# A change to a kernel

A Trainium2 kernel in raw Bass. Each change is traced through the code before it is run; then its result is given, and at the end why.

## The inputs

From the reference program:

~~~python
kernel_name = 'mk_seq_postln_d1_jaxref_r8_39c5bf'
~~~

The reference program's inputs, by name, type and shape:

~~~text
L0_attn_x: float32 [16, 256, 128]
L0_attn_Wg: float32 [128, 128]
L0_attn_bg: float32 [128]
L0_attn_Wv: float32 [128, 128]
L0_attn_bv: float32 [128]
L0_attn_Wo: float32 [128, 128]
L0_attn_bo: float32 [128]
L0_ffn_w_gate: float32 [352, 128]
L0_ffn_w_up: float32 [352, 128]
L0_ffn_w_down: float32 [128, 352]
~~~

## The kernel

This version passes the check below. Parts that the changes do not touch are left out, as marked.

~~~python
from contextlib import ExitStack
import concourse.bass as bass
from concourse import mybir
F32 = mybir.dt.float32
BF16 = mybir.dt.bfloat16
F16 = mybir.dt.float16
I32 = mybir.dt.int32
ALU = mybir.AluOpType
ACT = mybir.ActivationFunctionType
AX = mybir.AxisListType
P = 128
B, T, D = 16, 256, 128
NT = T // P
H = 16
HD = D // H
I = 352
QB = 16
XB = D // QB
HB = I // QB
KC = [(0, 128), (128, 128), (256, 96)]
PAIRS = H // 2
OW = HD + 1
VP = 32
HP = 3 * P
GROUPS = H // 4
GVR, YR, PR = 5, 4, 3
SCW = 384
ROUND = 1.5 * 2.0 ** 22
MASKED = -60000.0
KG = 32
ZS = 256.0
NUDGE = 1.0 + 2.0 ** -22
UNNUDGE = 1.0 - 2.0 ** -22
STEP, STEP_OFF = 2.0 ** 22, -4.0
LN_EPS = 1e-5
N2_LOW, N2_HIGH = 0.25, 1e30
FIRST, LAST = -3, B + 4
BATCH_STEPS = ("x^T psum", "x^T", "gv psum", "g", "v", "g*g", "|g|^2", "|g|")
HEAD_STEPS = ("gene", "norm", "value", "gene^T psum", "gene^T", "norm^T", "dot psum", "norms + 1e-8",
# ... lines 40 to 43 left out
TAIL_STEPS = ("attention^T psum", "attention^T", "projection psum", "x + projection", "y",
# ... lines 45 to 51 left out
BATCH_N, HEAD_N = len(BATCH_STEPS), len(HEAD_STEPS)
ALL_N = BATCH_N + H * HEAD_N + len(TAIL_STEPS)
def before(step, b, hd=None):
    if hd is not None:
        return b * ALL_N + 1 + hd * HEAD_N + (BATCH_N + HEAD_STEPS.index(step))
    if step in BATCH_STEPS:
        return b * ALL_N + 1 + BATCH_STEPS.index(step)
    return b * ALL_N + 1 + (BATCH_N + H * HEAD_N + TAIL_STEPS.index(step))
def need(eng, sem, n):
    if isinstance(n, int) and n <= 0:
        return
    eng.wait_ge(sem, n)
def layer(nc, x, x_turned, wgvT, WoT, bg, bv, bo, w_gate, w_up, w_down, out):
    with ExitStack() as ctx:
        def sb(name, shape, dt=F32):
            return ctx.enter_context(nc.sbuf_tensor(name, shape, dt))
        def ps(name, shape, dt=F32):
            return ctx.enter_context(nc.psum_tensor(name, shape, dt))
        def sem(name):
            return ctx.enter_context(nc.semaphore(name))
# ... lines 72 to 79 left out
        off = sb("off", [P, 1])
# ... lines 81 to 83 left out
        bias = sb("bias", [P, 2 * D])
# ... lines 85 to 91 left out
        WQ = 6 * P + I
# ... lines 93 to 109 left out
        gh = sb("gh", [P, NT * H, HD])
        A16 = sb("A16", [P, NT * H, 4, HD], F16)
        Bf = sb("Bf", [P, NT * H, HD])
        B16 = sb("B16", [P, NT * H, 4, HD], F16)
# ... lines 114 to 120 left out
        AT = sb("AT", [P, 2, 4, T], F16)
        BT = sb("BT", [P, 2, 4, T], F16)
        Pm = sb("Pm", [P, PR, 4, SCW])
        OTs = sb("OTs", [P, 2, T])
        orec = sb("orec", [P, NT * H])
        attn = sb("attn", [P, NT * H, HD])
# ... lines 127 to 130 left out
        mv1 = sb("mv1", [P, NT, 2])
        ve1 = sb("ve1", [P, NT])
        rstd1 = sb("rstd1", [P, NT])
        nm1 = sb("nm1", [P, NT])
        nb1 = sb("nb1", [P, NT])
        xmax = sb("xmax", [P, NT * XB])
        xs = sb("xs", [P, NT * XB])
        xr = sb("xr", [P, NT * XB])
        xn = sb("xn", [P, NT * D])
        xu = sb("xu", [P, NT * D])
# ... lines 141 to 161 left out
        S = ps("S", [P, 3, 512])
        OT = ps("OT", [P, 512])
        WA = ps("WA", [P, 512])
        WB = ps("WB", [P, 512])
        WC = ps("WC", [P, 512])
        WD = ps("WD", [P, 512])
# ... lines 168 to 183 left out
        s_gh = sem("s_gh")
        s_Ahi = sem("s_Ahi")
        s_Alo = sem("s_Alo")
        s_win = sem("s_win")
        s_fit = sem("s_fit")
        s_sum = sem("s_sum")
        s_Bhi = sem("s_Bhi")
        s_Blo = sem("s_Blo")
        s_A = sem("s_A")
        s_B = sem("s_B")
# ... lines 194 to 200 left out
        s_ob = sem("s_ob")
        s_on = sem("s_on")
        s_attn = sem("s_attn")
        s_aT = sem("s_aT")
        s_xac = sem("s_xac")
        s_wo = sem("s_wo")
        s_ln1 = sem("s_ln1")
        s_rs1 = sem("s_rs1")
        s_y1 = sem("s_y1")
        s_yo = sem("s_yo")
        s_xq = sem("s_xq")
# ... lines 212 to 215 left out
        s_h = sem("s_h")
        s_hs = sem("s_hs")
        s_hrn = sem("s_hrn")
        s_xu = sem("s_xu")
        s_hu = sem("s_hu")
        s_off = sem("s_off")
        s_hn = sem("s_hn")
# ... lines 223 to 277 left out
        def flag_set(eng):
            eng.wait_ge(s_flag, 1)
            return eng.value_load(flag[0:1, 0:1], min_val=0, max_val=1) == 1
        xv = x.rearrange("b (n p) d -> b p n d", p=P)
        ov = out.rearrange("b (n p) d -> b p n d", p=P)
        def settle(eng):
            eng.nop(nofuse=True)
        def live(x):
            return 0 <= x < B
        def b3(ap, q=QB):
            return ap.rearrange("p (b q) -> p b q", q=q)
        def bc(ap, n):
            return ap.rearrange("p (b a) -> p b a", a=1).to_broadcast([P, ap.shape[-1], n])
        def after_last(eng, *uses):
            for x, s_read, n in uses:
                if live(x):
                    eng.wait_ge(s_read, n)
                    return
        def gate_up_at(x, k):
            if k == 1 and x >= B - 3:
                return S[:, 0, 0:I], S[:, 1, 0:I]
            return WC[:, 0:I], WD[:, 0:I]
        def h_done(x):
            return NT * x + (2 if x < B - 3 else 1)
        def copied(t):
            return t if t <= B else t + 1
        def twice(t):
            return t[:, :, :].rearrange("p q (r d) -> p q r d", r=1).to_broadcast([P, NT * H, 2, HD])
# ... lines 306 to 345 left out
        def _(pool):
# ... lines 347 to 356 left out
            def band(m, fill):
                for k, sign in ((0, 1), (1, -1), (2, 1)):
                    blk = m[:, k * P:(k + 1) * P]
                    pool.affine_select(out=blk, in_=blk, compare_op=ALU.is_ge, fill=fill, base=0,
                                       pattern=[[sign, P]], channel_multiplier=-sign).then_inc(c_pool, 1)
# ... lines 362 to 376 left out
            def values_rest():
                pool.memset(gv[:, 2:GVR, :, H - 1:2 * H, OW:VP], 0.0).then_inc(c_pool, 1)
            def bias_rows():
                pool.wait_ge(c_dve, 2)
                pool.tensor_copy(biasp[:, :], bias[:, :]).then_inc(c_pool, 1)
                pool.wait_ge(c_pool, 24)
                pool.tensor_copy(bias16[0:1, :], biasp[0:1, :]).then_inc(c_pool, 1)
                pool.tensor_tensor(biasr[:, :], bias[:, :], biasp[:, :], ALU.subtract).then_inc(c_pool, 1)
                pool.wait_ge(c_pool, 26)
                pool.tensor_copy(biasp[:, :], biasr[:, :]).then_inc(c_pool, 1)
                pool.wait_ge(c_pool, 27)
                pool.tensor_copy(bias16[32:33, :], biasp[32:33, :]).then_inc(c_pool, 1)
                pool.wait_ge(c_pool, 28)
                pool.tensor_tensor(biasr[:, :], biasr[:, :], biasp[:, :], ALU.subtract).then_inc(c_pool, 1)
                pool.wait_ge(c_pool, 29)
                pool.tensor_copy(bias16[64:65, :], biasr[64:65, :]).then_inc(c_pool, 1)
                pool.wait_ge(c_pool, 30)
            def newton(x, steps):
                y0 = rn[:, :]
                pool.wait_ge(s_n2, 3 * x + 3)
                sd = seed[:, :].bitcast(F32)
                for k in steps:
                    src = sd if k == 0 else y0
                    if k:
                        pool.wait_ge(s_rn, 12 * x + 4 * k)
                    else:
                        need(pool, s_gh, x)
                    pool.tensor_tensor(nt0[:, :], src, src, ALU.mult).then_inc(s_rn, 1)
                    pool.wait_ge(s_rn, 12 * x + 4 * k + 1)
                    pool.tensor_tensor(nt0[:, :], nt0[:, :], n2[:, x, :], ALU.mult).then_inc(s_rn, 1)
                    pool.wait_ge(s_rn, 12 * x + 4 * k + 2)
                    settle(pool)
                    pool.tensor_scalar(nt0[:, :], nt0[:, :], -0.5, 1.5, ALU.mult, ALU.add).then_inc(s_rn, 1)
                    pool.wait_ge(s_rn, 12 * x + 4 * k + 3)
                    pool.tensor_tensor(y0, nt0[:, :], src, ALU.mult).then_inc(s_rn, 1)
            def h_over_scale(x, k):
                if k == 0:
                    pool.wait_ge(s_hs, 3 * x + 3)
                    need(pool, s_hn, NT * x)
                    pool.tensor_scalar(hrn[:, :, :].rearrange("p n b -> p (n b)"), hr[:, :], -UNNUDGE, 1.0,
                                       ALU.mult, ALU.mult).then_inc(s_hrn, 1)
                pool.wait_ge(s_hrn, x + 1)
                need(pool, s_hr, 2 * (NT * (x - 1) + k) + 2)
                pool.tensor_tensor(b3(hn[:, k]), b3(h[:, k]), bc(hrn[:, k], QB), ALU.mult).then_inc(s_hn, 1)
            def h_times_scale(x, k):
                pool.wait_ge(s_hr, 2 * (NT * x + k) + 2)
                need(pool, s_hqT, NT * (x - 1) + k + 1)
                pool.tensor_tensor(b3(hq[:, k, 0:I]), b3(hm[:, k]), bc(hs[:, k], QB), ALU.mult).then_inc(s_hq, 1)
            def rstd(x, mv, ve, r, nm, nb, s_in, n_in, s_out):
                pool.wait_ge(s_in, n_in)
                settle(pool)
                pool.tensor_scalar(ve[:, :], mv[:, :, 1], 1.0, LN_EPS, ALU.mult, ALU.add).then_inc(s_out, 1)
                pool.tensor_scalar(nm[:, :], mv[:, :, 0], -1.0, 1.0, ALU.mult, ALU.mult).then_inc(s_out, 1)
                pool.wait_ge(s_out, 4 * x + 1)
                pool.tensor_tensor(r[:, :], ve[:, :], mhalf[:, 0:NT], ALU.pow).then_inc(s_out, 1)
                pool.wait_ge(s_out, 4 * x + 3)
                pool.tensor_tensor(nb[:, :], nm[:, :], r[:, :], ALU.mult).then_inc(s_out, 1)
            for t in range(FIRST, LAST + 1):
                if live(t + 2):
                    newton(t + 2, (0, 1, 2) if t < 0 else (0,))
                if live(t - 2) and t != B + 1:
                    rstd(t - 2, mv1, ve1, rstd1, nm1, nb1, s_ln1, 5 * (t - 2) + 5, s_rs1)
                if live(t + 1):
                    pool.wait_ge(s_fit, 8 * (t + 1) + 8)
                    need(pool, s_B, t + 1)
                    pool.tensor_copy(B16[:, :, 0:3:2, :], twice(Bf)).then_inc(s_Bhi, 1)
                if live(t + 2) and t >= 0:
                    newton(t + 2, (1, 2))
                if live(t - 3):
                    h_over_scale(t - 3, 0)
                if live(t + 2):
                    pool.wait_ge(s_gh, t + 3)
                    need(pool, s_A, t + 2)
                    pool.tensor_copy(A16[:, :, 0:2, :], twice(gh)).then_inc(s_Ahi, 1)
                if t == -2:
                    values_rest()
                if t == -1:
                    bias_rows()
                if live(t - 3):
                    h_over_scale(t - 3, 1)
                    h_times_scale(t - 3, 0)
                if t == B:
                    rstd(B - 1, mv1, ve1, rstd1, nm1, nb1, s_ln1, 5 * B, s_rs1)
# ... lines 460 to 478 left out
        def _(act):
            def exps(x, p):
                if not live(x):
                    return
                group = GROUPS * x + p // 2
                need(act, s_pv, group - PR + 1)
                for k in range(2):
                    hd = 2 * p + k
                    act.wait_ge(s_sc, H * x + hd + 1)
                    act.activation(Pm[:, group % PR, hd % 4, :], S[:, (H * x + hd) % 3, 0:SCW],
                                   ACT.Exp, scale=1.0 / ZS).then_inc(s_exp, 1)
            def ln_apply(yy, r, nb, dst, s_done):
                for k in range(NT):
                    act.activation(dst[:, k, :], yy[:, k, :], ACT.Identity, bias=nb[:, k:k + 1],
                                   scale=r[:, k:k + 1]).then_inc(s_done, 1)
            def values_out(x, half):
                act.wait_ge(s_pv, GROUPS * x + 2 * half + 2)
                need(act, s_ob, x)
                act.activation(OTs[:, half, :], OT[:, 0:T], ACT.Copy).then_inc(s_ot, 1)
            def step_of_x(x):
                if x == 0:
                    act.wait_ge(s_off, 1)
                act.wait_ge(s_xq, 7 * x + 4)
                act.activation(xu[:, :], xn[:, :], ACT.Abs, bias=off[:, :], scale=STEP).then_inc(s_xu, 1)
            def step_of_h(x, k):
                act.wait_ge(s_hn, NT * x + k + 1)
                act.activation(hu[:, k], hn[:, k], ACT.Abs, bias=off[:, :], scale=STEP).then_inc(s_hu, 1)
            def apply_1(t):
                act.wait_ge(s_rs1, 4 * (t - 2) + 4)
                need(act, s_ln2, 5 * (t - 2 - YR) + 1)
                need(act, s_xq, 7 * (t - 2 - YR) + 4)
                ln_apply(y, rstd1, nb1, y1[:, (t - 2) % YR], s_y1)
            def tanh(x, k):
                act.wait_ge(s_gu, NT * x + k + 1)
                need(act, s_hh, NT * x + k - 1)
                act.activation(th[:, k, :], gate_up_at(x, k)[0], ACT.Tanh, scale=0.5).then_inc(s_th, 1)
            for t in range(FIRST, LAST + 1):
                if t > 0:
                    exps(t, 0)
                if t == B + 1:
                    apply_1(t)
                if live(t - 3):
                    tanh(t - 3, 1)
                if t == B + 1:
                    step_of_x(t - 2)
                if t > 0:
                    exps(t, 1)
                if live(t - 1):
# ... lines 527 to 537 left out
                        act.wait_ge(s_hqT, NT * (t - 4) + k + 1)
                        need(act, s_dn, t - 4)
                        act.activation(hqT[:, k, :], bank[:, 0:HP], ACT.Copy).then_inc(s_hqTc, 1)
                if live(t - 3):
                    step_of_h(t - 3, 0)
                if live(t - 2) and t != B + 1:
                    step_of_x(t - 2)
                exps(t, 4)
                if live(t + 1):
                    act.wait_ge(s_B, t + 2)
                    act.activation(BT[:, (t + 1) % 2].rearrange("p c t -> p (c t)"), WB16, ACT.Copy).then_inc(s_BT, 1)
                if live(t - 3):
                    step_of_h(t - 3, 1)
                exps(t, 5)
                if t == B:
                    act.wait_ge(s_aT, t)
                    need(act, s_wo, t - 1)
                    act.activation(xaT[:, 0:T], WC[:, 0:T], ACT.Copy).then_inc(s_xac, 1)
# ... lines 556 to 558 left out
                elif live(t - 1) or live(t - 2):
                    c0, c1 = 0 if live(t - 1) else T, 2 * T if live(t - 2) else T
                    if live(t - 1):
                        act.wait_ge(s_aT, t)
                    if live(t - 2):
                        act.wait_ge(s_xqT, t - 1)
                    need(act, s_wo, min(t - 1, B))
                    need(act, s_gu, NT * (min(t - 3, B - 1) + 1))
                    act.activation(xaT[:, c0:c1], WC[:, c0:c1], ACT.Copy).then_inc(s_xac, 1)
                if live(t):
                    values_out(t, 0)
                exps(t, 6)
                if t == -1:
                    act.wait_ge(s_far, 3 * (P // KG - 1))
                    exps(0, 0)
                if live(t + 3):
# ... lines 575 to 581 left out
                    need(act, s_pv, GROUPS * (x - GVR + 1))
                    act.activation(gv[:, x % GVR, :, :, 0:HD].rearrange("p n h d -> p (n h) d"),
                                   WA[:, :].rearrange("p (q d) -> p q d", d=HD), ACT.Copy).then_inc(s_gvc, 1)
                if live(t - 2):
                    tanh(t - 2, 0)
                exps(t, 7)
                if t == -1:
# ... lines 589 to 593 left out
            with act.If(flag_set(act)):
                with act.Fori(0, B) as b:
                    with act.Fori(0, H) as hd:
                        for k, (q0, q1) in enumerate(((0, P), (P, SCW))):
                            act.wait_ge(r_step, before("exp %d" % k, b, hd))
                            settle(act)
                            act.activation(r_p[:, q0:q1], r_c[:, q0:q1], ACT.Exp,
                                           scale=r_fit[:, k:k + 1]).then_inc(r_step, 1)
                    for k in range(NT):
                        act.wait_ge(r_step, before("tanh %d" % k, b))
# ... lines 604 to 606 left out
        def _(pe):
            def biases():
                pe.wait_ge(ld_b, 16 * 3)
                pe.wait_ge(c_dve, 1)
                pe.matmul(WC[:, 0:D], onesf[0:1, :], bgrow[:, :], start=True, stop=True)
                pe.matmul(WC[:, D:2 * D], bvrep[:, :], woT[:, :], start=True, stop=False)
                pe.matmul(WC[:, D:2 * D], onesf[0:1, :], borow[:, :], start=False, stop=True).then_inc(c_pe, 1)
            def turn_gate_up_weights():
                pe.wait_ge(c_dve, 11)
                for n, bank in ((0, WC), (1, WD)):
                    for c, (k0, kn) in enumerate(KC):
                        src = wf[0:kn, (3 * n + c) * P:(3 * n + c + 1) * P]
                        i = pe.transpose(bank[:, k0:k0 + kn], src, identf[0:kn, 0:kn])
                i.then_inc(c_pe, 1)
            def turn_down_weights():
                pe.wait_ge(c_dve, 13)
                for c, (k0, kn) in enumerate(KC):
                    i = pe.transpose(WD[0:kn, c * P:(c + 1) * P], wf[:, 6 * P + k0:6 * P + k0 + kn], identf[:, :])
                i.then_inc(c_pe, 1)
# ... lines 626 to 668 left out
            def values_back(x):
                after_last(pe, (x + 2, s_fit, 8 * (x + 2) + 5))
                after_last(pe, (x + 3, s_gvc, x + 4))
                need(pe, s_attn, x)
                pe.wait_ge(s_ot, 2 * x + 2)
                for n in range(NT):
                    for half in range(2):
                        o = (n * H + 8 * half) * OW
                        i = pe.matmul(WA[:, o:o + 8 * OW], OTs[:, half, n * P:(n + 1) * P],
                                      pick[:, :, :, :].rearrange("p c g e -> p (c g e)"), start=True, stop=True)
                i.then_inc(s_ob, 1)
            def project(t):
                after_last(pe, (t + 2, s_fit, 8 * (t + 2) + 1), (t + 1, s_BT, t + 2),
                           (t - 2, s_ln1, 5 * (t - 2) + 1))
                pe.wait_ge(s_xac, t)
                for k in range(NT):
                    pe.matmul(WB[:, k * D:(k + 1) * D], xaT[:, k * P:(k + 1) * P], woT[:, :],
                              start=(k == 0), stop=False)
                pe.matmul(WB[:, 0:T].rearrange("p (n d) -> p n d", n=NT), ones16[:, :],
                          bias16[:, D:2 * D].rearrange("p (a d) -> p a d", a=1).to_broadcast([P, NT, D]),
                          start=False, stop=True).then_inc(s_wo, 1)
            def gate_up(x, k, g, u):
                lhs = xaT[:, T + k * P:T + (k + 1) * P]
                pe.matmul(g, lhs, wguT[:, 0:I], start=True, stop=True)
                pe.matmul(u, lhs, wguT[:, I:2 * I], start=True, stop=True).then_inc(s_gu, 1)
            def turn16(src, s_done):
                for c in range(4):
                    for n in range(NT):
                        i = pe.transpose(WB16[:, c * T + n * P:c * T + (n + 1) * P], src[:, n * H + 4 * c:n * H + 4 * c + 4].rearrange("p h r d -> p (h r d)"),
                                         ident16[:, :])
                i.then_inc(s_done, 1)
            for t in range(FIRST, LAST + 1):
# ... lines 701 to 753 left out
                if live(t - 1):
                    after_last(pe, *wc_last)
                    pe.wait_ge(s_attn, t)
                    for k in range(NT):
                        i = pe.transpose(WC[:, k * P:(k + 1) * P],
                                         attn[:, k * H:(k + 1) * H, :].rearrange("p h d -> p (h d)"), identf[:, :])
                    i.then_inc(s_aT, 1)
                if t == B:
                    project(t)
                if live(t - 2):
                    after_last(pe, *wc_last)
                    pe.wait_ge(s_xq, 7 * (t - 2) + 7)
                    for k in range(NT):
                        i = pe.transpose(WC[:, T + k * P:T + (k + 1) * P], xm[:, k * D:(k + 1) * D], identf[:, :])
                    i.then_inc(s_xqT, 1)
# ... lines 769 to 817 left out
            def turn_back(dst, src, rows=P):
                for n in range(NT):
                    i = pe.transpose(dst[0:rows, n * P:(n + 1) * P], src(n), identf[:, :])
                return i
# ... lines 822 to 895 left out
        def _(dve):
# ... lines 897 to 903 left out
            def weights_to_scale():
                dve.wait_ge(ld_f, 16 * 5)
                dve.tensor_reduce(wq_max[:, :], b3(wf[:, :]), AX.X, ALU.max, apply_absolute_value=True)\
                    .then_inc(c_dve, 1)
                dve.wait_ge(c_dve, 3)
                dve.tensor_scalar(wq_s[:, :], wq_max[:, :], 1.0 / 6.0, 1e-12, ALU.mult, ALU.max).then_inc(c_dve, 1)
                dve.wait_ge(c_dve, 4)
                dve.tensor_scalar(wq_max[:, :], wq_s[:, :], NUDGE, None, ALU.mult).then_inc(c_dve, 1)
                dve.wait_ge(c_dve, 5)
                dve.reciprocal(wq_r[:, :], wq_max[:, :]).then_inc(c_dve, 1)
                dve.wait_ge(c_dve, 6)
                dve.tensor_tensor(b3(wf[:, :]), b3(wf[:, :]), bc(wq_r[:, :], QB), ALU.mult).then_inc(c_dve, 1)
            def weights_exponent():
                dve.wait_ge(c_dve, 7)
                dve.tensor_scalar(wq_u[:, :].bitcast(I32), wf[:, :].bitcast(I32), 0x7F800000, None,
                                  ALU.bitwise_and).then_inc(c_dve, 1)
                dve.wait_ge(c_dve, 8)
                dve.tensor_scalar(wq_u[:, :], wq_u[:, :], 1.0, ROUND, ALU.max, ALU.mult).then_inc(c_dve, 1)
            def weights_round():
                dve.wait_ge(c_dve, 9)
                dve.tensor_tensor(wq_m[:, :], wf[:, :], wq_u[:, :], ALU.add).then_inc(c_dve, 1)
            def weights_grid():
                dve.wait_ge(c_dve, 10)
                dve.tensor_tensor(wq_m[:, :], wq_m[:, :], wq_u[:, :], ALU.subtract).then_inc(s_setup, 1)
            def weights_scaled():
                dve.wait_ge(s_setup, 1)
                dve.tensor_tensor(b3(wf[:, :]), b3(wq_m[:, :]), bc(wq_s[:, :], QB), ALU.mult).then_inc(c_dve, 1)
            def gate_up_weights():
                dve.wait_ge(c_pe, 2)
                dve.tensor_copy(wguT[:, 0:I], WC[:, 0:I]).then_inc(c_dve, 1)
                dve.tensor_copy(wguT[:, I:2 * I], WD[:, 0:I]).then_inc(c_dve, 1)
            def down_weights():
                dve.wait_ge(c_pe, 3)
                dve.tensor_scalar(wdT[:, 0:2, :].rearrange("p c n -> p (c n)"), WD[:, 0:2 * P], 0.5, None,
                                  ALU.mult).then_inc(c_dve, 1)
                dve.tensor_scalar(wdT[0:I - 2 * P, 2, :], WD[0:I - 2 * P, 2 * P:3 * P], 0.5, None,
                                  ALU.mult).then_inc(c_dve, 1)
            def gene_size(x, step):
                need(dve, s_n2, 3 * x + step)
                if step == 0:
                    dve.wait_ge(s_gsq, x + 1)
                    dve.tensor_reduce(n2[:, x, :], gsq[:, :, :], AX.X, ALU.add).then_inc(s_n2, 1)
                elif step == 1:
                    need(dve, s_rn, 12 * x)
                    dve.tensor_scalar(seed[:, :], n2[:, x, :].bitcast(I32), 1, None,
                                      ALU.logical_shift_right).then_inc(s_n2, 1)
                else:
                    dve.tensor_scalar(seed[:, :], seed[:, :], -1.0, float(0x5F3759DF), ALU.mult,
                                      ALU.add).then_inc(s_n2, 1)
            def sizes_in_range():
                every = n2[:, :, :].rearrange("p b h -> p (b h)")
                dve.wait_ge(s_n2, 3 * B)
                dve.tensor_scalar(ok[:, :], every, N2_LOW, None, ALU.is_ge).then_inc(s_okmin, 1)
                dve.wait_ge(s_okmin, 1)
                dve.scalar_tensor_tensor(out=ok[:, :], in0=every, scalar=N2_HIGH, in1=ok[:, :],
                                         op0=ALU.is_le, op1=ALU.mult).then_inc(s_okmin, 1)
                dve.wait_ge(s_okmin, 2)
                dve.tensor_reduce(ok[:, 0:1], ok[:, :], AX.X, ALU.min).then_inc(s_okmin, 1)
            def ln_sums(x, s, yy, st):
                dve.wait_ge(s, 5 * x + 1)
                for k in range(NT):
                    dve.bn_stats(st[:, k, :], yy[:, k, :]).then_inc(s, 1)
            def ln_aggr(x, s, st, mv):
                dve.wait_ge(s, 5 * x + 3)
                settle(dve)
                for k in range(NT):
                    dve.bn_aggr(mv[:, k, :], st[:, k, :]).then_inc(s, 1)
            def residual_1(x):
                dve.wait_ge(s_wo, x + 1)
                dve.wait_ge(ld_r[x % 2], 16 * (x // 2 + 1))
                need(dve, s_y1, NT * x)
                dve.tensor_tensor(y[:, :, :], x_res[:, x % 2],
                                  WB[:, 0:T].rearrange("p (n d) -> p n d", n=NT), ALU.add).then_inc(s_ln1, 1)
            def residual_2(t):
                dve.wait_ge(s_dn, t - 3)
                need(dve, s_yo, NT * (t - 4))
                dve.tensor_tensor(y2[:, :, :], y1[:, (t - 4) % YR],
                                  WD[:, 0:T].rearrange("p (n d) -> p n d", n=NT), ALU.add).then_inc(s_ln2, 1)
            def gate(x, k):
                dve.wait_ge(s_th, NT * x + k + 1)
                need(dve, s_h, NT * x + k)
                dve.scalar_tensor_tensor(out=hh[:, :], in0=th[:, k, :], scalar=1.0, in1=gate_up_at(x, k)[0],
                                         op0=ALU.add, op1=ALU.mult).then_inc(s_hh, 1)
            def up(x, k):
                dve.wait_ge(s_hh, NT * x + k + 1)
                need(dve, s_hn, NT * (x - 1) + k + 1)
                dve.tensor_tensor(h[:, k, :], hh[:, :], gate_up_at(x, k)[1], ALU.mult).then_inc(s_h, 1)
            def round_h(x, k, step):
                if step == 0:
                    dve.wait_ge(s_hu, NT * x + k + 1)
                    need(dve, s_hq, NT * (x - 1) + k + 1)
                    op = ALU.add
                else:
                    dve.wait_ge(s_hr, 2 * (NT * x + k) + 1)
                    op = ALU.subtract
                dve.scalar_tensor_tensor(out=hm[:, k], in0=hu[:, k], scalar=ROUND, in1=hm[:, k] if step else hn[:, k],
                                         op0=ALU.max, op1=op).then_inc(s_hr, 1)
            def h_scale(x, step):
                need(dve, s_hs, 3 * x + step)
                if step == 0:
                    dve.wait_ge(s_h, NT * x + NT)
                    dve.tensor_reduce(hmax[:, :], b3(h[:, :, :].rearrange("p n i -> p (n i)")), AX.X, ALU.max,
                                      apply_absolute_value=True).then_inc(s_hs, 1)
                elif step == 1:
                    need(dve, s_hq, NT * x)
                    dve.tensor_scalar(hs[:, :, :].rearrange("p n b -> p (n b)"), hmax[:, :], 1.0 / 6.0, 2e-12,
                                      ALU.mult, ALU.max).then_inc(s_hs, 1)
                else:
                    need(dve, s_hrn, x)
                    dve.reciprocal(hr[:, :], hs[:, :, :].rearrange("p n b -> p (n b)")).then_inc(s_hs, 1)
            def quant_x(x, step):
                y1f = y1[:, x % YR].rearrange("p n d -> p (n d)")
                if step:
                    dve.wait_ge(s_xq, 7 * x + step)
                if step == 0:
                    dve.wait_ge(s_y1, NT * x + NT)
                    i = dve.tensor_reduce(xmax[:, :], b3(y1f), AX.X, ALU.max, apply_absolute_value=True)
                elif step == 1:
                    i = dve.tensor_scalar(xs[:, :], xmax[:, :], 1.0 / 6.0, 1e-12, ALU.mult, ALU.max)
                elif step == 2:
                    i = dve.reciprocal(xr[:, :], xs[:, :])
                elif step == 3:
                    i = dve.scalar_tensor_tensor(out=b3(xn[:, :]), in0=b3(y1f), scalar=-UNNUDGE, in1=bc(xr[:, :], QB),
                                                 op0=ALU.mult, op1=ALU.mult)
                elif step == 4:
                    dve.wait_ge(s_xu, x + 1)
                    i = dve.scalar_tensor_tensor(out=xn[:, :], in0=xu[:, :], scalar=ROUND, in1=xn[:, :],
                                                 op0=ALU.max, op1=ALU.add)
                elif step == 5:
                    i = dve.scalar_tensor_tensor(out=xn[:, :], in0=xu[:, :], scalar=ROUND, in1=xn[:, :],
                                                 op0=ALU.max, op1=ALU.subtract)
                else:
                    need(dve, s_xqT, x)
                    i = dve.tensor_tensor(b3(xm[:, :]), b3(xn[:, :]), bc(xs[:, :], QB), ALU.mult)
                i.then_inc(s_xq, 1)
            for t in range(FIRST, LAST + 1):
                if live(t - 2) and t != B + 1:
                    residual_1(t - 2)
                if live(t + 1):
                    n = 8 * (t + 1)
                    dve.wait_ge(s_sum, t + 2)
                    dve.tensor_reduce(tot[:, :], WA[:, 0:NT * H].rearrange("p (n h) -> p h n", n=NT), AX.X, ALU.add)\
                        .then_inc(s_fit, 1)
                if live(t - 2) and t != B + 1:
                    ln_sums(t - 2, s_ln1, y, st1)
# ... lines 1049 to 1053 left out
                if live(t + 1):
                    dve.wait_ge(s_fit, n + 6)
                    dve.tensor_tensor(fit[:, :].rearrange("p (n h) -> p n h", n=NT),
                                      rden[:, :].rearrange("p (n h) -> p n h", n=NT),
                                      rtot[:, :].rearrange("p (a h) -> p a h", a=1)
                                      .to_broadcast([P, NT, H]), ALU.mult).then_inc(s_fit, 1)
                if live(t + 1):
                    dve.wait_ge(s_fit, n + 7)
                    need(dve, s_Blo, t + 1)
                    dve.scalar_tensor_tensor(out=Bf[:, :, :], in0=gh[:, :, :], scalar=ZS / 2, in1=bc(fit[:, :], HD),
                                             op0=ALU.mult, op1=ALU.mult).then_inc(s_fit, 1)
                if t == 2:
                    gate_up_weights()
                if t == B + 1:
                    for step in range(7):
                        quant_x(t - 2, step)
                    residual_2(t)
                    ln_sums(t - 4, s_ln2, y2, st2)
                    ln_aggr(t - 4, s_ln2, st2, mv2)
                if live(t - 3):
                    gate(t - 3, 1)
                    up(t - 3, 1)
                if live(t - 3):
                    h_scale(t - 3, 0)
                if live(t + 1):
                    dve.wait_ge(s_Bhi, t + 2)
                    need(dve, s_B, t + 1)
                    dve.tensor_tensor(B16[:, :, 1:4:2, :], twice(Bf), B16[:, :, 0:3:2, :], ALU.subtract).then_inc(s_Blo, 1)
                if live(t - 3):
                    h_scale(t - 3, 1)
                if live(t + 2):
                    dve.wait_ge(s_rn, 12 * (t + 2) + 12)
                    dve.wait_ge(s_gvc, t + 3)
                    need(dve, s_Alo, t + 2)
                    dve.tensor_tensor(gh[:, :, :],
                                      gv[:, (t + 2) % GVR, :, 0:H, 0:HD].rearrange("p n h d -> p n h d"),
                                      bc(rn[:, :], HD), ALU.mult).then_inc(s_gh, 1)
                if t == -2:
                    for k in range(3):
                        gene_size(1, k)
                if live(t - 3):
                    h_scale(t - 3, 2)
                if t == B:
                    dve.wait_ge(s_ob, t)
                    o = WA[:, 0:NT * H * OW].rearrange("p (q e) -> p q e", e=OW)
                    dve.reciprocal(orec[:, :], o[:, :, HD]).then_inc(s_on, 1)
                    dve.wait_ge(s_on, t)
                    need(dve, s_aT, t - 1)
                    dve.tensor_tensor(attn[:, :, :], o[:, :, 0:HD], bc(orec[:, :], HD), ALU.mult).then_inc(s_attn, 1)
                if live(t - 2) and t != B + 1:
                    quant_x(t - 2, 0)
                    quant_x(t - 2, 1)
                    quant_x(t - 2, 2)
                if live(t - 1) and t < B:
                    dve.wait_ge(s_ob, t)
                    o = WA[:, 0:NT * H * OW].rearrange("p (q e) -> p q e", e=OW)
                    dve.reciprocal(orec[:, :], o[:, :, HD]).then_inc(s_on, 1)
                if live(t - 2) and t != B + 1:
                    quant_x(t - 2, 3)
                if live(t - 1) and t < B:
                    dve.wait_ge(s_on, t)
                    need(dve, s_aT, t - 1)
                    dve.tensor_tensor(attn[:, :, :], o[:, :, 0:HD], bc(orec[:, :], HD), ALU.mult).then_inc(s_attn, 1)
                if live(t + 2):
                    dve.wait_ge(s_Ahi, t + 3)
                    need(dve, s_A, t + 2)
                    dve.tensor_tensor(A16[:, :, 2:4, :], twice(gh), A16[:, :, 0:2, :], ALU.subtract).then_inc(s_Alo, 1)
                if live(t - 2) and t != B + 1:
                    quant_x(t - 2, 4)
                    quant_x(t - 2, 5)
                    quant_x(t - 2, 6)
                if t == 2:
                    down_weights()
                if live(t - 3):
                    round_h(t - 3, 0, 0)
                if live(t - 4) and t != B + 1:
# ... lines 1130 to 1134 left out
                if t == B:
                    residual_1(B - 1)
                    ln_sums(B - 1, s_ln1, y, st1)
                if t == B:
                    ln_aggr(B - 1, s_ln1, st1, mv1)
                if live(t - 4) and t != B + 1:
                    ln_aggr(t - 4, s_ln2, st2, mv2)
                if live(t + 2):
                    n = 8 * (t + 2)
                    dve.wait_ge(s_win, t + 3)
                    dve.tensor_tensor(gw[:, :, :].rearrange("p h d -> p (h d)"), gh[:, :, :].rearrange("p h d -> p (h d)"),
                                      WB[:, 0:T], ALU.mult).then_inc(s_fit, 1)
                if live(t + 2):
                    dve.wait_ge(s_fit, n + 1)
                    dve.tensor_reduce(rs[:, :], gw[:, :, :], AX.X, ALU.add).then_inc(s_fit, 1)
                if live(t - 3):
                    round_h(t - 3, 1, 0)
                if live(t + 2):
                    dve.wait_ge(s_fit, n + 2)
                    dve.tensor_scalar(den[:, :], rs[:, :], 0.5 / T, 1.0, ALU.mult, ALU.add).then_inc(s_fit, 1)
                if live(t - 3):
                    round_h(t - 3, 1, 1)
                if live(t + 2):
                    dve.wait_ge(s_fit, n + 3)
                    dve.reciprocal(rden[:, :], den[:, :]).then_inc(s_fit, 1)
                if live(t - 2):
                    gate(t - 2, 0)
                if live(t + 3) and t != -2:
                    gene_size(t + 3, 0)
                if live(t - 2):
                    up(t - 2, 0)
                if live(t + 3) and t != -2:
                    gene_size(t + 3, 1)
                    gene_size(t + 3, 2)
                if t == -3:
                    dve.wait_ge(c_pe, 1)
                    dve.tensor_copy(bias[:, :], WC[:, 0:2 * D]).then_inc(c_dve, 1)
                if t == 0:
                    weights_to_scale()
# ... lines 1174 to 1180 left out
            dve.wait_ge(s_oksum, 1)
            dve.tensor_scalar(flag[:, :], WC[0:1, 0:1], P - 0.5, None, ALU.is_lt).then_inc(s_flag, 1)
            def quantise(b, name, src, n):
                nb = n // QB
# ... lines 1185 to 1376 left out
def kernel(**inputs):
# ... lines 1378 to 1391 left out
    for name, a in laid.items():
        a = np.ascontiguousarray(a)
        arrays[name + "_dram"] = a
        args.append(nc.dram_tensor(name + "_dram", a.shape, mybir.dt.from_np(a.dtype), kind="ExternalInput").ap())
    out = nc.dram_tensor("out_dram", (B, T, D), F32, kind="ExternalOutput").ap()
# ... lines 1397 to 1399 left out
~~~

## The check

Each version is built for the chip and then run in the instruction-level simulator with its race detector on. The run must end, and the outputs must be finite and agree with the reference within bounds. A version can fail by a data race, a semaphore race, a deadlock, NaN or inf, wrong values, a read of memory that it has not written, or a refusal by the build. The simulator fills memory that was never written with NaN and refuses most reads of bytes that still belong to an earlier tile. The race detector takes semaphore waits and drains, with what follows from them, as order. Queue order serves between TensorE's matmuls and transposes, except in the row-tile case below; on another engine it does not order a compute instruction's write after an earlier compute instruction's read, whatever the distance. It also counts as data races, when nothing orders them, two engines on one PSUM bank and 32-partition quadrant, reads included; two matmuls from different row tiles of one tiling mode into one bank and quadrant; and two Pool instructions in which different Q7 cores both read or both write the same 16 partitions, the cores being counted from each operand's start partition. A wait on an engine's compute instruction covers its earlier compute instructions. Most reads of SBUF or PSUM bytes last written under another tensor's name are refused, padding included.

## Change 1, to the kernel above

~~~diff
--- before.py
+++ after.py
@@ -216,7 +216,6 @@
         s_h = sem("s_h")
         s_hs = sem("s_hs")
         s_hrn = sem("s_hrn")
-        s_xu = sem("s_xu")
         s_hu = sem("s_hu")
         s_off = sem("s_off")
         s_hn = sem("s_hn")
@@ -391,11 +390,11 @@
                 pool.wait_ge(c_pool, 29)
                 pool.tensor_copy(bias16[64:65, :], biasr[64:65, :]).then_inc(c_pool, 1)
                 pool.wait_ge(c_pool, 30)
-            def newton(x, steps):
+            def newton(x):
                 y0 = rn[:, :]
                 pool.wait_ge(s_n2, 3 * x + 3)
                 sd = seed[:, :].bitcast(F32)
-                for k in steps:
+                for k in range(3):
                     src = sd if k == 0 else y0
                     if k:
                         pool.wait_ge(s_rn, 12 * x + 4 * k)
@@ -433,17 +432,13 @@
                 pool.tensor_tensor(nb[:, :], nm[:, :], r[:, :], ALU.mult).then_inc(s_out, 1)
             for t in range(FIRST, LAST + 1):
                 if live(t + 2):
-                    newton(t + 2, (0, 1, 2) if t < 0 else (0,))
-                if live(t - 2) and t != B + 1:
-                    rstd(t - 2, mv1, ve1, rstd1, nm1, nb1, s_ln1, 5 * (t - 2) + 5, s_rs1)
+                    newton(t + 2)
                 if live(t + 1):
                     pool.wait_ge(s_fit, 8 * (t + 1) + 8)
                     need(pool, s_B, t + 1)
                     pool.tensor_copy(B16[:, :, 0:3:2, :], twice(Bf)).then_inc(s_Bhi, 1)
-                if live(t + 2) and t >= 0:
-                    newton(t + 2, (1, 2))
-                if live(t - 3):
-                    h_over_scale(t - 3, 0)
+                if live(t - 2) and t != B + 1:
+                    rstd(t - 2, mv1, ve1, rstd1, nm1, nb1, s_ln1, 5 * (t - 2) + 5, s_rs1)
                 if live(t + 2):
                     pool.wait_ge(s_gh, t + 3)
                     need(pool, s_A, t + 2)
@@ -453,6 +448,7 @@
                 if t == -1:
                     bias_rows()
                 if live(t - 3):
+                    h_over_scale(t - 3, 0)
                     h_over_scale(t - 3, 1)
                     h_times_scale(t - 3, 0)
                 if t == B:
@@ -495,18 +491,15 @@
                 act.wait_ge(s_pv, GROUPS * x + 2 * half + 2)
                 need(act, s_ob, x)
                 act.activation(OTs[:, half, :], OT[:, 0:T], ACT.Copy).then_inc(s_ot, 1)
-            def step_of_x(x):
-                if x == 0:
+            def step_of_h(x, k):
+                if x == 0 and k == 0:
                     act.wait_ge(s_off, 1)
-                act.wait_ge(s_xq, 7 * x + 4)
-                act.activation(xu[:, :], xn[:, :], ACT.Abs, bias=off[:, :], scale=STEP).then_inc(s_xu, 1)
-            def step_of_h(x, k):
                 act.wait_ge(s_hn, NT * x + k + 1)
                 act.activation(hu[:, k], hn[:, k], ACT.Abs, bias=off[:, :], scale=STEP).then_inc(s_hu, 1)
             def apply_1(t):
                 act.wait_ge(s_rs1, 4 * (t - 2) + 4)
                 need(act, s_ln2, 5 * (t - 2 - YR) + 1)
-                need(act, s_xq, 7 * (t - 2 - YR) + 4)
+                need(act, s_xq, 9 * (t - 2 - YR) + 4)
                 ln_apply(y, rstd1, nb1, y1[:, (t - 2) % YR], s_y1)
             def tanh(x, k):
                 act.wait_ge(s_gu, NT * x + k + 1)
@@ -519,8 +512,6 @@
                     apply_1(t)
                 if live(t - 3):
                     tanh(t - 3, 1)
-                if t == B + 1:
-                    step_of_x(t - 2)
                 if t > 0:
                     exps(t, 1)
                 if live(t - 1):
@@ -538,11 +529,9 @@
                         act.wait_ge(s_hqT, NT * (t - 4) + k + 1)
                         need(act, s_dn, t - 4)
                         act.activation(hqT[:, k, :], bank[:, 0:HP], ACT.Copy).then_inc(s_hqTc, 1)
+                exps(t, 4)
                 if live(t - 3):
                     step_of_h(t - 3, 0)
-                if live(t - 2) and t != B + 1:
-                    step_of_x(t - 2)
-                exps(t, 4)
                 if live(t + 1):
                     act.wait_ge(s_B, t + 2)
                     act.activation(BT[:, (t + 1) % 2].rearrange("p c t -> p (c t)"), WB16, ACT.Copy).then_inc(s_BT, 1)
@@ -565,9 +554,6 @@
                     need(act, s_wo, min(t - 1, B))
                     need(act, s_gu, NT * (min(t - 3, B - 1) + 1))
                     act.activation(xaT[:, c0:c1], WC[:, c0:c1], ACT.Copy).then_inc(s_xac, 1)
-                if live(t):
-                    values_out(t, 0)
-                exps(t, 6)
                 if t == -1:
                     act.wait_ge(s_far, 3 * (P // KG - 1))
                     exps(0, 0)
@@ -582,6 +568,9 @@
                     need(act, s_pv, GROUPS * (x - GVR + 1))
                     act.activation(gv[:, x % GVR, :, :, 0:HD].rearrange("p n h d -> p (n h) d"),
                                    WA[:, :].rearrange("p (q d) -> p q d", d=HD), ACT.Copy).then_inc(s_gvc, 1)
+                if live(t):
+                    values_out(t, 0)
+                exps(t, 6)
                 if live(t - 2):
                     tanh(t - 2, 0)
                 exps(t, 7)
@@ -762,7 +751,7 @@
                     project(t)
                 if live(t - 2):
                     after_last(pe, *wc_last)
-                    pe.wait_ge(s_xq, 7 * (t - 2) + 7)
+                    pe.wait_ge(s_xq, 9 * (t - 2) + 9)
                     for k in range(NT):
                         i = pe.transpose(WC[:, T + k * P:T + (k + 1) * P], xm[:, k * D:(k + 1) * D], identf[:, :])
                     i.then_inc(s_xqT, 1)
@@ -979,6 +968,10 @@
                 need(dve, s_yo, NT * (t - 4))
                 dve.tensor_tensor(y2[:, :, :], y1[:, (t - 4) % YR],
                                   WD[:, 0:T].rearrange("p (n d) -> p n d", n=NT), ALU.add).then_inc(s_ln2, 1)
+            def low_B(x):
+                dve.wait_ge(s_Bhi, x + 1)
+                need(dve, s_B, x)
+                dve.tensor_tensor(B16[:, :, 1:4:2, :], twice(Bf), B16[:, :, 0:3:2, :], ALU.subtract).then_inc(s_Blo, 1)
             def gate(x, k):
                 dve.wait_ge(s_th, NT * x + k + 1)
                 need(dve, s_h, NT * x + k)
@@ -1014,7 +1007,7 @@
             def quant_x(x, step):
                 y1f = y1[:, x % YR].rearrange("p n d -> p (n d)")
                 if step:
-                    dve.wait_ge(s_xq, 7 * x + step)
+                    dve.wait_ge(s_xq, 9 * x + step)
                 if step == 0:
                     dve.wait_ge(s_y1, NT * x + NT)
                     i = dve.tensor_reduce(xmax[:, :], b3(y1f), AX.X, ALU.max, apply_absolute_value=True)
@@ -1023,15 +1016,17 @@
                 elif step == 2:
                     i = dve.reciprocal(xr[:, :], xs[:, :])
                 elif step == 3:
-                    i = dve.scalar_tensor_tensor(out=b3(xn[:, :]), in0=b3(y1f), scalar=-UNNUDGE, in1=bc(xr[:, :], QB),
+                    i = dve.scalar_tensor_tensor(out=b3(xn[:, :]), in0=b3(y1f), scalar=UNNUDGE, in1=bc(xr[:, :], QB),
                                                  op0=ALU.mult, op1=ALU.mult)
                 elif step == 4:
-                    dve.wait_ge(s_xu, x + 1)
-                    i = dve.scalar_tensor_tensor(out=xn[:, :], in0=xu[:, :], scalar=ROUND, in1=xn[:, :],
-                                                 op0=ALU.max, op1=ALU.add)
+                    i = dve.tensor_scalar(xu[:, :].bitcast(I32), xn[:, :].bitcast(I32), 0x7F800000, None,
+                                          ALU.bitwise_and)
                 elif step == 5:
-                    i = dve.scalar_tensor_tensor(out=xn[:, :], in0=xu[:, :], scalar=ROUND, in1=xn[:, :],
-                                                 op0=ALU.max, op1=ALU.subtract)
+                    i = dve.tensor_scalar(xu[:, :], xu[:, :], 1.0, ROUND, ALU.max, ALU.mult)
+                elif step == 6:
+                    i = dve.tensor_tensor(xn[:, :], xn[:, :], xu[:, :], ALU.add)
+                elif step == 7:
+                    i = dve.tensor_tensor(xn[:, :], xn[:, :], xu[:, :], ALU.subtract)
                 else:
                     need(dve, s_xqT, x)
                     i = dve.tensor_tensor(b3(xm[:, :]), b3(xn[:, :]), bc(xs[:, :], QB), ALU.mult)
@@ -1065,26 +1060,21 @@
                 if t == 2:
                     gate_up_weights()
                 if t == B + 1:
-                    for step in range(7):
+                    for step in range(9):
                         quant_x(t - 2, step)
                     residual_2(t)
                     ln_sums(t - 4, s_ln2, y2, st2)
                     ln_aggr(t - 4, s_ln2, st2, mv2)
+                if t < 0 and live(t + 1):
+                    low_B(t + 1)
                 if live(t - 3):
                     gate(t - 3, 1)
                     up(t - 3, 1)
-                if live(t - 3):
-                    h_scale(t - 3, 0)
-                if live(t + 1):
-                    dve.wait_ge(s_Bhi, t + 2)
-                    need(dve, s_B, t + 1)
-                    dve.tensor_tensor(B16[:, :, 1:4:2, :], twice(Bf), B16[:, :, 0:3:2, :], ALU.subtract).then_inc(s_Blo, 1)
-                if live(t - 3):
-                    h_scale(t - 3, 1)
                 if live(t + 2):
                     dve.wait_ge(s_rn, 12 * (t + 2) + 12)
                     dve.wait_ge(s_gvc, t + 3)
                     need(dve, s_Alo, t + 2)
+                    need(dve, s_fit, 8 * (t + 2))
                     dve.tensor_tensor(gh[:, :, :],
                                       gv[:, (t + 2) % GVR, :, 0:H, 0:HD].rearrange("p n h d -> p n h d"),
                                       bc(rn[:, :], HD), ALU.mult).then_inc(s_gh, 1)
@@ -1092,38 +1082,39 @@
                     for k in range(3):
                         gene_size(1, k)
                 if live(t - 3):
+                    h_scale(t - 3, 0)
+                if t >= 0 and live(t + 1):
+                    low_B(t + 1)
+                if live(t - 3):
+                    h_scale(t - 3, 1)
                     h_scale(t - 3, 2)
-                if t == B:
+                if live(t - 2) and t < B:
+                    for step in range(4):
+                        quant_x(t - 2, step)
+                if live(t - 1):
                     dve.wait_ge(s_ob, t)
                     o = WA[:, 0:NT * H * OW].rearrange("p (q e) -> p q e", e=OW)
                     dve.reciprocal(orec[:, :], o[:, :, HD]).then_inc(s_on, 1)
+                if live(t - 2) and t < B:
+                    quant_x(t - 2, 4)
+                if live(t - 1):
                     dve.wait_ge(s_on, t)
                     need(dve, s_aT, t - 1)
                     dve.tensor_tensor(attn[:, :, :], o[:, :, 0:HD], bc(orec[:, :], HD), ALU.mult).then_inc(s_attn, 1)
-                if live(t - 2) and t != B + 1:
-                    quant_x(t - 2, 0)
-                    quant_x(t - 2, 1)
-                    quant_x(t - 2, 2)
-                if live(t - 1) and t < B:
-                    dve.wait_ge(s_ob, t)
-                    o = WA[:, 0:NT * H * OW].rearrange("p (q e) -> p q e", e=OW)
-                    dve.reciprocal(orec[:, :], o[:, :, HD]).then_inc(s_on, 1)
-                if live(t - 2) and t != B + 1:
-                    quant_x(t - 2, 3)
-                if live(t - 1) and t < B:
-                    dve.wait_ge(s_on, t)
-                    need(dve, s_aT, t - 1)
-                    dve.tensor_tensor(attn[:, :, :], o[:, :, 0:HD], bc(orec[:, :], HD), ALU.mult).then_inc(s_attn, 1)
+                if t == B:
+                    for step in range(5):
+                        quant_x(t - 2, step)
+                if live(t - 2) and t <= B:
+                    quant_x(t - 2, 5)
+                    quant_x(t - 2, 6)
+                    quant_x(t - 2, 7)
+                    quant_x(t - 2, 8)
+                if t == 2:
+                    down_weights()
                 if live(t + 2):
                     dve.wait_ge(s_Ahi, t + 3)
                     need(dve, s_A, t + 2)
                     dve.tensor_tensor(A16[:, :, 2:4, :], twice(gh), A16[:, :, 0:2, :], ALU.subtract).then_inc(s_Alo, 1)
-                if live(t - 2) and t != B + 1:
-                    quant_x(t - 2, 4)
-                    quant_x(t - 2, 5)
-                    quant_x(t - 2, 6)
-                if t == 2:
-                    down_weights()
                 if live(t - 3):
                     round_h(t - 3, 0, 0)
                 if live(t - 4) and t != B + 1:
@@ -1135,37 +1126,39 @@
                 if t == B:
                     residual_1(B - 1)
                     ln_sums(B - 1, s_ln1, y, st1)
-                if t == B:
                     ln_aggr(B - 1, s_ln1, st1, mv1)
+                if live(t - 3):
+                    round_h(t - 3, 1, 0)
                 if live(t - 4) and t != B + 1:
                     ln_aggr(t - 4, s_ln2, st2, mv2)
+                if live(t - 3):
+                    round_h(t - 3, 1, 1)
+                early_genes = live(t + 3) and t >= 0
+                if early_genes:
+                    gene_size(t + 3, 0)
                 if live(t + 2):
                     n = 8 * (t + 2)
                     dve.wait_ge(s_win, t + 3)
                     dve.tensor_tensor(gw[:, :, :].rearrange("p h d -> p (h d)"), gh[:, :, :].rearrange("p h d -> p (h d)"),
                                       WB[:, 0:T], ALU.mult).then_inc(s_fit, 1)
+                if early_genes:
+                    gene_size(t + 3, 1)
                 if live(t + 2):
                     dve.wait_ge(s_fit, n + 1)
                     dve.tensor_reduce(rs[:, :], gw[:, :, :], AX.X, ALU.add).then_inc(s_fit, 1)
-                if live(t - 3):
-                    round_h(t - 3, 1, 0)
+                if early_genes:
+                    gene_size(t + 3, 2)
                 if live(t + 2):
                     dve.wait_ge(s_fit, n + 2)
                     dve.tensor_scalar(den[:, :], rs[:, :], 0.5 / T, 1.0, ALU.mult, ALU.add).then_inc(s_fit, 1)
-                if live(t - 3):
-                    round_h(t - 3, 1, 1)
-                if live(t + 2):
                     dve.wait_ge(s_fit, n + 3)
                     dve.reciprocal(rden[:, :], den[:, :]).then_inc(s_fit, 1)
                 if live(t - 2):
                     gate(t - 2, 0)
-                if live(t + 3) and t != -2:
-                    gene_size(t + 3, 0)
-                if live(t - 2):
                     up(t - 2, 0)
-                if live(t + 3) and t != -2:
-                    gene_size(t + 3, 1)
-                    gene_size(t + 3, 2)
+                if t in (-3, -1):
+                    for k in range(3):
+                        gene_size(t + 3, k)
                 if t == -3:
                     dve.wait_ge(c_pe, 1)
                     dve.tensor_copy(bias[:, :], WC[:, 0:2 * D]).then_inc(c_dve, 1)
~~~

### Trace

1. The diff, in order.
 - Semaphore `s_xu` removed.
 - Pool: `newton` runs all three steps at once. `rstd` moves behind the `B16` high copy. `h_over_scale(t-3,0)` moves behind the `A16` high copy.
 - Act: `step_of_x` is gone with both calls. `s_off` is now awaited in `step_of_h`. `apply_1` uses 9 per batch. `exps(t,4)` moves before `step_of_h(t-3,0)`. `values_out(t,0)` and `exps(t,6)` move behind the gv copy.
 - PE: the `s_xq` wait becomes 9x+9.
 - DVE: `low_B` is a helper (before `gh` for t<0, after it for t>=0). `quant_x` has nine steps on `xn`/`xu`. `gh` gains a wait on `s_fit`. `h_scale`, the quant steps, `reciprocal`/`attn`, `down_weights`, `A16` low, `round_h` and `gene_size` are reordered.

2. `s_xq` counts. Each `quant_x` call increments once, and steps 0..8 give nine per batch. For t=2..B-1, steps 0-3, then 4, then 5-8 are issued. At t=B, `range(5)` and then 5-8 give 9. At t=B+1, `range(9)` runs while `t <= B` is false. Batches 0..15 each get nine, in order. PE waits 9(t-2)+9, which for x=0 is 9. `apply_1` waits 9(x-YR)+4, so step 3, the last reader of `y1f`, is finished. The printed waits agree.

3. Quantiser values. Was the sign turned consistently? Before, `xn` held -v, and the steps gave u-v and then u-(u-v). Now step 3 has `scalar=UNNUDGE`, so `xn`=v, and steps 6 and 7 give (v+u)-u. The value u is max(exponent part,1)*1.5*2^22. For |v|<2 the spacing at 1.5*2^22 is 0.5. For v=3 it is 1.5*2^23 with spacing 1. For v=5 it is 1.5*2^24 with spacing 2. Those are the grids that `weights_exponent` builds for the weights. `UNNUDGE` pushes exact ties slightly inward, as before. The path for h keeps its own negative sign in `hrn` and its Abs trick. The signs match.

4. Operand legality and hazards of steps 4-8. The mask is int32 to int32 with an immediate in SBUF, the same form as on `wq_u`. `xu` is written whole by step 4 before step 5 reads it. Every step waits for 9x+step, so `xu`, `xn` and `xs` are not overwritten before the preceding batch's step 8 ends. Step 0 writes `xmax`, whose last reader was observed by the prior step 2's wait. Step 8 keeps `need(dve, s_xqT, x)` for `xm`. Act no longer touches `xn` or `xu`, so removing `s_xu` loses no needed edge.

5. `off` and `s_off`. Act first reads `off` now in `step_of_h(0,0)` at t=3, behind `if x == 0 and k == 0: act.wait_ge(s_off, 1)`. Nothing on Act reads it sooner in the printed lines.

6. `gh` against its readers. At t>=0 `gh` for t+2 is written before `low_B(t+1)`. Could `Bf` still be reading `gh`? `Bf` carries the eighth `s_fit` increment of t+1, and the new `need(dve, s_fit, 8 * (t + 2))` equals 8(t+1)+8 exactly. `A16` readers are covered by `s_Alo` at t+2, `gw` by the same `s_fit` count. At t=-2 the count is 0 and nothing has been read. `low_B` reads only `Bf` and `B16`, so the order against `gh` is free.

7. Newton and seeds. `newton(x)` waits `s_n2` 3x+3. x=0 is sized at t=-3, x=1 at t=-2, x=2 at t=-1 (`t in (-3, -1)`), x=3 at t=0 (`early_genes`), x=15 at t=12. None is missing or doubled. Before overwriting `rn`, step 0 has `need(pool, s_gh, x)`. `gene_size` step 1 waits `s_rn` 12x, after the previous batch's last Newton step. Both hold.

8. Pool/DVE cycles. Pool round t=5: newton(7), then `s_fit` 56 for B16 hi, `rstd(3)`, then `s_gh` 8, A16 hi, then `s_hs` 9. DVE issues `Bf`, gate/up, gh (needs `s_rn` 96, from newton(7)), h_scale(2,0), low_B (needs `s_Bhi` 7), h_scale 1 and 2, then quant on `s_y1` 8. Each wait is met by something earlier on the other queue. `rstd` needs `ln_aggr(3)` (`s_ln1` 20). Its printed place is partly omitted, but the sums stand at the head of the round. No cycle here.

9. Attention and tail. At t=B-1, steps 0-3 need only y1. Then `s_ob` 15, step 4, attn, steps 5-8. PE takes aT before the xm transposes. At t=B, attn precedes all quant steps, so PE's `project(B)` wait on `s_xac` can be met before `s_xq` is asked for. `rstd(B-1)` at Pool's end needs `ln_aggr(B-1)`, which DVE issues after `A16`/`round_h`. `round_h(B-3,0,0)` needs `s_hu`, from Act after Pool's `h_over_scale`, which precedes that `rstd`. No loop.

10. `round_h(t-3,1,0)` now precedes `gw`. It waits `s_hu` 2(t-3)+2, from Act after the BT copy, which needs `s_B` t+2, which in turn needs `s_Blo`, already issued. Its `hm` slot is guarded by `s_hq` 2(t-4)+2 from Pool's preceding round. It waits for nothing behind `gw`.

11. Early genes. DVE now waits `s_gsq` t+4 before the `gw` that raises `s_fit` to 8(t+2)+1, and `project(t)` waits for that count. If PE issued `project(t)` before gv's product for t+3, the two would lock. The PE loop's order for t<B is left out, so this stays open. WA allows the product from attn(t-1) onward, which DVE issues earlier. The `t >= 0` guard leaves the first rounds in the old order.

12. Act's gv copy now precedes `values_out(t,0)` and `exps(t,6)`. PE must then produce gv(t+3) without first needing `s_ot` 2t+1 or pair 6's exponentials. WA is released by `attn` (`s_attn` t), which needs `s_ob` t, and that needs `s_ot` 2t from the preceding batch, so buffers impose no loop. PE's queue order there is left out. `down_weights` before `A16` low at t=2 likewise rests on the unseen place of `turn_down_weights()`; its own producer wait is `c_dve` 13, met by `gate_up_weights` earlier.

13. Act's other moves. `exps(t,4)` needs only scores. `step_of_h(t-3,0)` needs `s_hn`, from Pool after `A16` hi, which waits `s_gh` t+3 and `s_A` t+2, both available without Act's BT copy of this round. No lock.

14. Weighing. Counts, values, overwrites and the printed waits all close. The riskiest new access is the early write of `gh`, closed by `need(dve, s_fit, 8 * (t + 2))`. The remaining doubt is a deadlock through PE's unprinted issue order around gv(t+3) (steps 11 and 12); nothing printed creates one. The forecast is that the version passes.

Verdict before the run: it passes the check (chance of passing: 79 in 100).

### Result

The version passed the check. It also gave the right result on a Trainium2 chip.

## Why change 1 passed

A near version failed with a data race:

~~~text
RaceCondition: Single-core race (core 0)
WRITE(gh) without proper synchronization with prior op READ(gh) which is DVE instruction #41, but this WRITE is only synchronized with DVE instructions through #40.
Prior Instruction I-8140 : DVE TensorScalarPtr wait:S[s_Blo]>=1 out=[dt.float32@Bf_set:[[256, 128], [1, 256]]] in=[dt.float32@gh_set:[[256, 128], [1, 256]], 128, dt.float32@fit_set:[[32, 128], [1, 32], [0, 8]]] op0=AluOpType.mult reverse0=False op1=AluOpType.mult reverse1=False apply_transpose=False is_tensor_scalar_addr=False is_scalar_tensor_tensor=True is_tensor_tensor_scan=False negate_second_output=False  update:S[s_fit]++1
[cut]
~~~

From that version to this one:

~~~diff
--- before.py
+++ after.py
@@ -1075,4 +1075,5 @@
                     dve.wait_ge(s_gvc, t + 3)
                     need(dve, s_Alo, t + 2)
+                    need(dve, s_fit, 8 * (t + 2))
                     dve.tensor_tensor(gh[:, :, :],
                                       gv[:, (t + 2) % GVR, :, 0:H, 0:HD].rearrange("p n h d -> p n h d"),
~~~

The easiest place to break is the overwrite of the single buffer `gh`. The `Bf` instruction reads `gh` for batch t+1, and later in the same round `dve.tensor_tensor(gh[:, :, :], ...)` writes it for batch t+2.

The earlier kernel ordered the pair twice for t >= 0. The low half of `B16` waited on `s_Bhi` before `gh` was written, and Pool raises `s_Bhi` only after `pool.wait_ge(s_fit, 8 * (t + 1) + 8)`. `newton(t + 2, (1, 2))` also stood behind that same Pool wait, so `s_rn` at 12(t+2)+12 carried the order too.

The change removes both: `low_B(t + 1)` now follows `gh`, and `newton(t + 2)` runs whole before the `B16` copy. For t < 0, `low_B` still comes first.

`need(dve, s_fit, 8 * (t + 2))` restores the edge, since `Bf` makes the eighth increment of batch t+1. The near version lacks only that line. Its message names the `Bf` read with `wait:S[s_Blo]>=1`, which is t = 0; the write is then likely `gh` for batch 2, and the missing wait is for 16. "only synchronized with DVE instructions through #40" stops one short of the reader, #41.

The deciding rule is the check's text: off TensorE, queue order does not order a compute instruction's write after an earlier compute instruction's read.

The trace in hindsight. Step 6 decided it: it found the `Bf` read and matched 8(t+1)+8 with 8(t+2). It did not name the two removed protections, `s_Bhi` through the old low-half order and `s_rn` through the split Newton.

Step 4 is false in "Every step waits for 9x+step": step 0 has no `s_xq` wait (`if step:`) and waits only for `s_y1`. Its conclusion stands, because step 1 waits 9x+1.

Step 13 is false in "`exps(t,4)` needs only scores": `exps` also has `need(act, s_pv, group - PR + 1)`, here `s_pv` 4t, which the preceding batch's groups supply. Step 9 names `A16` in the round t = B, but `live(t + 2)` is false there, so only `round_h` stands before `ln_aggr(B - 1, ...)`. Neither slip changes the forecast.

Step 10's "from Pool's preceding round" rests on left-out lines, since `h_times_scale` for k = 1 is not printed. Steps 8, 9, 11 and 12 also leaned on unseen order. The pass settles the deadlock doubts of steps 11 and 12 for this version. The near version without the wait was not run on a chip, as far as is shown.

To carry over. When a write to a single buffer is moved ahead of an instruction whose wait carried the order behind an earlier read, list every indirect path to that read, including those through another engine, and check that a remaining wait or an explicit drain covers the reader.
